# A change to a kernel

A Trainium2 kernel in raw Bass. Each change is traced through the code before it is run; then its result is given, and at the end why.

## The inputs

The reference program's inputs, by name, type and shape:

~~~text
x: float32 [625, 768]
src: int32 [20625]
dst: int32 [20625]
L0_gnn_W: float32 [768, 768]
L0_gnn_b: float32 [768]
L0_mix_W_qkv: float32 [768, 2304]
L0_mix_W_proj: float32 [768, 768]
L0_mix_b_proj: float32 [768]
L0_mix_proj_mat: float32 [266, 64]
L0_ffn_gate_w: float32 [768, 16]
L0_ffn_gate_b: float32 [16]
L0_ffn_fc1_w: float32 [16, 768, 1536]
L0_ffn_fc1_b: float32 [16, 1536]
L0_ffn_ln_w: float32 [16, 1536]
L0_ffn_ln_b: float32 [16, 1536]
L0_ffn_fc2_w: float32 [16, 1536, 768]
L0_ffn_fc2_b: float32 [16, 768]
~~~

## The kernel

This version passes the check below. Parts that the changes do not touch are left out, as marked.

~~~python
import math
from contextlib import ExitStack
import concourse.bass as bass
from concourse import mybir
F32 = mybir.dt.float32
F32R = mybir.dt.float32r
BF16 = mybir.dt.bfloat16
F16 = mybir.dt.float16
I32 = mybir.dt.int32
U32 = mybir.dt.uint32
ALU = mybir.AluOpType
ACT = mybir.ActivationFunctionType
AX = mybir.AxisListType
N, D = 625, 768
# ... lines 15 to 27 stand in the diff
H, HD, M = 12, 64, 266
# ... lines 29 to 31 left out
MC = 112
LR = 96
E, F = 16, 1536
# ... lines 35 to 41 left out
ROUND = 12582912.0
# ... lines 43 to 45 left out
TSPLIT = [(0, 320), (320, N)]
WIDE = 100
# ... lines 48 to 57 stand in the diff
    def __call__(self, ins):
# ... lines 59 to 73 left out
        link(dve.scalar_tensor_tensor(out=y, in0=tmp, scalar=1.5, in1=y, op0=ALU.subtract, op1=ALU.mult))
def gps_kernel(nc, x, src, dst, gnn_w, gnn_b, w_qkv, w_proj, b_proj, proj_mat, gate_w, gate_b,
# ... lines 76 to 78 left out
    with ctx:
        base0 = (nc.sbuf_base + 31) // 32 * 32
        def at(name, offset, shape, dt=F32):
            return nc.alloc_sbuf_tensor_at(name, shape, dt, offset=base0 + offset)
# ... lines 83 to 99 left out
        SMALL = LOOP + 30720 + 3104
# ... lines 101 to 117 left out
        xn = at("xn", 162560, [TP, NT, D])
        xhi = at("xhi", 88832, [128, C, N + 1], F32R)
        xlo = at("xlo", 73728, [128, C, N + 1], F32R)
        ao = at("ao", 88832, [TP, NT, D])
# ... lines 122 to 127 left out
        vext = at("vext", 134400, [TP, NT, H, HD + 1])
        adj = at("adj", 132128, [TP, BUCKETS * TP])
# ... lines 130 to 147 stand in the diff
        def mid(name, shape, dt=F32):
            nonlocal m0
            size = 2 if dt in (BF16, F16) else 4
# ... lines 151 to 163 stand in the diff
        etcmp = mid("etcmp", [128, 2, BUCKETS])
# ... lines 165 to 185 left out
        member = rt("member", [TP, NT, E], BF16)
# ... lines 187 to 204 left out
        s0 = SMALL
# ... lines 206 to 211 left out
        assert SMALL >= 184320 + NT * D * 4
# ... lines 213 to 223 stand in the diff
        lnst = at("lnst", s0 + 1472, [TP, NT, 2, 6])
        lnmv = at("lnmv", s0 + 1728, [TP, NT, 2])
        lnrs = at("lnrs", s0 + 1792, [TP, 5, NT])
        sel2 = at("sel2", s0 + 3488, [128, WIDE + 10])
        diag = at("diag", s0 + 2496, [TAILS, H])
# ... lines 229 to 236 stand in the diff
        shared = small("shared", [128, NT, 2], I32)
# ... lines 238 to 249 left out
        ones = small("ones", [128, WIDE])
        assert base0 + s0 <= nc.sbuf_usable_end, (base0 + s0, nc.sbuf_usable_end)
        banks = ctx.enter_context(nc.psum_tensor("banks", [128, 8 * 512], F32))
        bank = [banks[:, 512 * b:512 * b + 512] for b in range(8)]
# ... lines 254 to 256 left out
        def sem(name):
            return ctx.enter_context(nc.semaphore(name))
        plan, uses, turn = {}, [0] * 8, 0
        def groups(keys, banks):
            nonlocal turn
            for key in keys:
                b = banks[turn % len(banks)]
                turn += 1
                uses[b] += 1
                plan[key] = (b, uses[b])
        R3, R8 = [5, 6, 7], list(range(8))
        T8 = [("c", c) for c in range(C)] + [("l", 0), ("l", 4)]
        groups([("pt", 0)], R3)
        groups([("xt",) + k for k in T8], R3)
# ... lines 271 to 303 left out
            turn = before_o
# ... lines 305 to 312 stand in the diff
                groups([(name, i, s)], [banks[s]])
# ... lines 314 to 334 left out
        def filled(last, key):
            last.then_inc(full[plan[key][0]], 1)
# ... lines 337 to 340 left out
        def emptied(ins, key):
            ins.then_inc(free[plan[key][0]], 1)
        def sems(names):
            return [sem(n) for n in names.split()]
        ld_x = [sem(f"ld_x{i}") for i in range(NT)]
        ld_idx, ld_bias, ld_proj, ld_gate, ld_ln, ld_wp, ld_eb, ld_gb, ld_table, ld_edges, ld_offs, ld_bf = sems(
# ... lines 347 to 349 left out
        st_padrow, st_pad, st_slot, st_epad, st_offs, st_bias = sems(
            "st_padrow st_pad st_slot st_epad st_offs st_bias")
# ... lines 352 to 360 stand in the diff
        gate_pad, shared_rows, shared_ok, xt_zero = sems("gate_pad shared_rows shared_ok xt_zero")
        x1_ok, xn2_ok, pad_ok, sc_ok, ex_ok, member_ok, slots_ok, btab_ok = sems(
# ... lines 363 to 365 left out
        w1_hi, w2_hi, w1_lo, w2_lo, w1_lo_pool, w2_lo_pool, w1_used, w2_used = sems(
            "w1_hi w2_hi w1_lo w2_lo w1_lo_pool w2_lo_pool w1_used w2_used")
        gidx_ok, gathered, x_turned, xthi_ok, xtlo_ok = sems("gidx_ok gathered x_turned xthi_ok xtlo_ok")
        fc1_ok, gelu_ok, ln_own, ln_ok, h_turned, v_scaled, hthi_ok, htlo_ok = sems(
            "fc1_ok gelu_ok ln_own ln_ok h_turned v_scaled hthi_ok htlo_ok")
        fc2_ok, y_ok, sidx_ok, scattered = sems("fc2_ok y_ok sidx_ok scattered")
        def done(eng, key):
            b, n = plan[key]
            eng.wait_ge(full[b], n)
# ... lines 375 to 392 stand in the diff
                if kind == "c":
# ... lines 394 to 399 left out
        def all_turned(eng, name):
            for kind, k in T8:
                taken(eng, (name, kind, k))
# ... lines 403 to 410 left out
        def split_low(dve, name, s):
            dve.wait_ge(half_hi, HALVES.index((name, s)) + 1)
            dve.tensor_tensor(wlow[name][:, :, 384 * s:384 * s + 384], wraw[name][:, :, 384 * s:384 * s + 384],
                              high_half(name, s)[:, :, :].bitcast(F32), ALU.subtract).then_inc(half_lo, 1)
# ... lines 415 to 453 left out
            return lambda eng, second, e: split_lo(eng, second, e, units)
# ... lines 455 to 462 stand in the diff
            sp.dma_start(wraw["h"][:, :, :], gnn_w.rearrange("(c p) n -> p c n", c=C)).then_inc(ld_w["h"], 16)
# ... lines 464 to 467 left out
            sp.wait_ge(epad_ok, 1)
            sp.dma_start(edge_dram.rearrange("(p w) a -> p w a", p=128), epad[:, :, :].bitcast(I32)).then_inc(st_epad, 16)
# ... lines 470 to 476 stand in the diff
            sp.wait_ge(bias_ok, 1)
# ... lines 478 to 480 left out
            for i in range(NT):
                for a, b in ((0, 112), (112, TP)):
                    sp.dma_start(xs[a:b, i, :], x[TP * i + a:TP * i + b, :]).then_inc(ld_x[i], 16)
# ... lines 484 to 545 left out
                load_first(j)
# ... lines 547 to 552 stand in the diff
            pool.memset(ident[:, :], 0.0)
# ... lines 554 to 570 left out
            pool.memset(sel2[0:64, 10:11], 0.5).then_inc(const_ok, 1)
            pool.wait_ge(const_ok, 2)
            pool.memset(sel2[64:128, 11:12], 0.5).then_inc(const_ok, 1)
            pool.wait_ge(const_ok, 3)
# ... lines 575 to 593 stand in the diff
            pool.affine_select(out=eye[:, :], in_=eye[:, :], compare_op=ALU.not_equal, fill=1.0, base=4 * TP,
                               pattern=[[-1, 8 * TP]], channel_multiplier=1).then_inc(eye_ok, 1)
# ... lines 596 to 598 left out
            pool.tensor_tensor(bias2[:, 0, :], bias2[:, 0, :], bias2[:, 1, :], ALU.add).then_inc(x_biased, 1)
            pool.wait_ge(x_biased, 1)
# ... lines 601 to 639 left out
            def gather(b):
# ... lines 641 to 643 left out
                pool.indirect_dma_start(out=xg[:, :], out_offset=None, in_=xn2_dram,
                                        in_offset=bass.IndirectOffsetOnAxis(ap=gidx[:, 0:1], axis=0)).then_inc(gathered, 16)
# ... lines 646 to 710 left out
        def _(dve):
            link = Chain(dve, dve_own)
            def norm(rows, to, p, own):
                width = rows.shape[-1]
                step = 512 if width % 512 == 0 else 384
                parts = width // step
# ... lines 717 to 722 left out
                return dve.tensor_scalar(to, rows, mv[0:p, 0:1], rs[0:p, 3:4], ALU.subtract, ALU.mult)
# ... lines 724 to 730 stand in the diff
            dve.scalar_tensor_tensor(out=epair[:, :, :].rearrange("p k a -> p a k"), in0=eq[:, :, :], scalar=-float(TP), in1=ef[:, :, :],
# ... lines 732 to 736 left out
            link(last)
# ... lines 738 to 744 stand in the diff
                dve.tensor_copy(etot[:, 0:1], elast[:, 0:1])
                dve.tensor_tensor(etot[:, 1:BUCKETS], elast[:, 1:BUCKETS], elast[:, 0:BUCKETS - 1], ALU.subtract).then_inc(etot_ok, 1)
            def edge_slots():
                ps = read(dve, ("er", 0))
                link(dve.tensor_scalar(etiles[:, :], ps[:, 32:32 + BUCKETS], 1.0 / 128, 127.0 / 128 - 0.5 + 0.5 / 128, ALU.mult, ALU.add))
# ... lines 750 to 776 stand in the diff
                region, quarter, at_column = eregion[:, 0, :], eregion[:, 1, :], eregion[:, 2, :]
# ... lines 778 to 783 left out
                dve.tensor_copy(eoffs[:, :], at_column).then_inc(eoffs_ok, 1)
            def split_biases():
                dve.wait_ge(ld_bf, 32)
                link(dve.tensor_copy(bias_s[:, 0, :], bias_f[:, :]))
                link(dve.tensor_tensor(bias_f[:, :], bias_f[:, :], bias_s[:, 0, :], ALU.subtract))
# ... lines 789 to 800 stand in the diff
                    ins = dve.bn_stats(lnst[:, i, n, :], xs[:, i, 384 * n:384 * n + 384])
                return ins
            def x_lower(kind, k):
                dve.wait_ge(xhi_ok, T8.index((kind, k)) + 1)
                ps = bank[plan[("xt", kind, k)][0]]
                if kind == "c":
                    ins = dve.tensor_tensor(xlo[:, k, 0:4 * TP], ps[:, 0:4 * TP], xhi[:, k, 0:4 * TP].bitcast(F32), ALU.subtract)
                else:
                    n = min(C, k + 4) - k
                    ins = dve.tensor_tensor(xlo[:, k:k + n, 4 * TP:N], ps[:, 0:n * TP].rearrange("p (c t) -> p c t", t=TP),
                                            xhi[:, k:k + n, 4 * TP:N].bitcast(F32), ALU.subtract)
                emptied(ins, ("xt", kind, k))
# ... lines 813 to 818 left out
            link(last)
# ... lines 820 to 840 stand in the diff
                    taken(dve, (name, o, s))
                if n == C + 1:
                    done(dve, ("sqk", 0))
                elif n >= 2:
                    dve.wait_ge(sq_used, n - 1 if n <= C else n - 2)
                of = kt if name == "k" else qt
                dve.tensor_tensor(sq[:, n % 2, :], of[:, o, :], of[:, o, :], ALU.mult).then_inc(sq_ok, 1)
# ... lines 848 to 855 left out
            for i in range(NT):
                taken(dve, ("ddk", i, H - 1))
# ... lines 858 to 884 stand in the diff
                for h in (2 * p, 2 * p + 1):
# ... lines 886 to 888 left out
                dve.tensor_tensor(nbias[:, 3, n:n + 2], nbias[:, 3, n:n + 2], nbias[:, 1, n:n + 2],
                                  ALU.subtract).then_inc(qbias_ok, 1)
# ... lines 891 to 914 left out
            for i in range(NT):
                for p in range(H // 2):
                    for r in AHEAD[p] if i + 1 < NT else ():
# ... lines 918 to 926 stand in the diff
                        sums = ps[0:TP, 0:6 * (HD + 1)].rearrange("p (h d) -> p h d", h=6)
                        link(dve.reciprocal(rden[:, g, :], sums[:, :, HD]))
# ... lines 929 to 953 stand in the diff
            rsqrt(dve, link, dinv[:, 3, :], dinv[:, 0, :], 0.0, dinv[:, 1, :], dinv[:, 2, :])
            for i in range(NT):
                done(dve, ("h", i, 1))
                taken(dve, ("h", i, 0))
                taken(dve, ("h", i, 1))
# ... lines 959 to 967 stand in the diff
            split_lo(dve, False, 0, range(2, C))
            def x1_and_norm(i):
                for s in range(2):
                    ps = read(dve, ("gnn", i, s))
                    part = xs[:, i, 384 * s:384 * s + 384]
# ... lines 973 to 1118 left out
        def _(act):
            for m in range(3):
                rows = min(MC, M - MC * m)
                for half in range(2):
                    act.dma_start(prow[0:rows, m, HD * half:HD * half + HD],
                                  proj_mat[MC * m:MC * m + rows, :]).then_inc(ld_proj, 16)
            for n, of in enumerate((ln_w, ln_b)):
                act.dma_start(lnrow[:, 2 * n:2 * n + 2, :],
                              of.rearrange("(t e) (c p) -> (e c) t p", t=2, c=FC)).then_inc(ld_ln, 16)
            ps = read(act, ("pt", 0))
            emptied(act.activation(projt[:, :], ps[:, 0:M], ACT.Copy), ("pt", 0))
# ... lines 1130 to 1136 stand in the diff
            for n, (kind, k) in enumerate(T8):
                ps = read(act, ("xt", kind, k))
                if kind == "c":
                    act.activation(xhi[:, k, 0:4 * TP], ps[:, 0:4 * TP], ACT.Copy).then_inc(xhi_ok, 1)
# ... lines 1141 to 1150 left out
            def take_rows(name, i, s):
# ... lines 1152 to 1154 left out
                else:
# ... lines 1156 to 1163 stand in the diff
            for s in range(2):
# ... lines 1165 to 1176 left out
            def copy_keys(i):
# ... lines 1178 to 1206 stand in the diff
                    n = H * i + h
# ... lines 1208 to 1240 left out
            for n in range(0, COUNT_BANKS, 2):
                width = min(4, BUCKETS - 4 * n) * TP
# ... lines 1243 to 1345 left out
        def _(pe):
            pe.wait_ge(const_ok, 3)
            pe.wait_ge(ld_proj, 96)
            ps = fill(pe, ("pt", 0))
            for m in range(3):
# ... lines 1351 to 1363 stand in the diff
                ps = fill(pe, key) if first else bank[plan[key][0]]
# ... lines 1365 to 1370 left out
                    last.then_inc(sq_used, 1)
# ... lines 1372 to 1378 stand in the diff
                for s in range(2):
# ... lines 1380 to 1385 stand in the diff
                            for k, (a, w) in enumerate(((xhi, hi[:, c, :]), (xhi, lo[:, c, 384 * s:384 * s + 384]), (xlo, hi[:, c, :]))):
                                last = pe.matmul(ps[0:TP, 0:384], a[:, c, t], w, start=c == 0 and k == 0,
                                                 stop=c == C - 1 and k == 2)
                        filled(last, (name, i, s))
                        if NT * s + i in after:
                            after[NT * s + i]()
            def columns_times(name, o, squares=None):
# ... lines 1393 to 1396 left out
                for s, (a, b) in enumerate(TSPLIT):
                    ps = fill(pe, (name, o, s))
                    for c in range(C):
# ... lines 1400 to 1402 left out
                                             start=c == 0 and k == 0, stop=c == C - 1 and k == 2)
# ... lines 1404 to 1410 stand in the diff
            def project(name, of, i, h):
# ... lines 1412 to 1484 left out
            for i in range(NT):
# ... lines 1486 to 1502 stand in the diff
                    if t % OFFSETS == 0:
# ... lines 1504 to 1529 stand in the diff
            for o in range(NT):
                for b in range(NT):
# ... lines 1532 to 1546 stand in the diff
            def turn_xn2(i):
# ... lines 1548 to 1614 left out
            def places():
# ... lines 1616 to 1625 stand in the diff
            pe.wait_ge(sel_ok, 4)
# ... lines 1627 to 1670 left out
def kernel(**inputs):
# ... lines 1672 to 1683 left out
    edge_dram = nc.dram_tensor("edge_dram", (128 * ET_TILES, 2), I32, kind="Internal").ap()
# ... lines 1685 to 1690 left out
~~~

## The check

Each version is built for the chip and then run in the instruction-level simulator with its race detector on. The run must end, and the outputs must be finite and agree with the reference within bounds. A version can fail by a data race, a semaphore race, a deadlock, NaN or inf, wrong values, a read of memory that it has not written, or a refusal by the build. The simulator fills memory that was never written with NaN and refuses most reads of bytes that still belong to an earlier tile.

## Change 1, to the kernel above

~~~diff
--- before.py
+++ after.py
@@ -15,13 +15,16 @@
 TP, NT = 125, 5
 C = D // 128
 EDGES = 20625
-ET = EDGES // TP
+ET = (EDGES + 127) // 128
+REST = EDGES - 128 * (ET - 1)
 BUCKETS = NT * NT
 ET_TILES = (EDGES + BUCKETS * 127) // 128
-RING = 48
+BATCH, RING = 8, 5
+BATCHES = (ET_TILES + BATCH - 1) // BATCH
 EDGE_RANGE = 32768.0
 IN_FLIGHT = 8
-ONES_AT, MAX_AT = 16, 76
+MAX_AT = 62
+HALVES_OF_EDGES = [(0, ET // 2), (ET // 2, ET)]
 OFFSETS = 16
 REGION = [512 * (r // 4) + TP * (r % 4) for r in range(BUCKETS)]
 COUNT_BANKS = (BUCKETS + 3) // 4
@@ -48,10 +51,12 @@
 GATE = 96
 GATES_TOGETHER = NT - 1
 FIXED = NT - 1
-TILES_BESIDE = 7 * C
+FIRST_BESIDE, LAST_BESIDE = 3, 8
 HALVES = [("h", 0), ("h", 1), ("v", 0), ("v", 1), ("k", 0), ("k", 1), ("q", 0), ("q", 1)]
 POOL_W1 = 0
 END_TURN_AT = 6
+def tiles_before(n):
+    return ET_TILES * max(0, min(n, LAST_BESIDE) - FIRST_BESIDE) // (LAST_BESIDE - FIRST_BESIDE)
 class Chain:
     def __init__(self, eng, sem, base=0):
         self.eng, self.sem, self.base, self.n = eng, sem, base, 0
@@ -130,18 +135,19 @@
         hrow = at("hrow", 168448, [TP, NT, D])
         wp = at("wp", 150016, [128, C, D])
         xs = at("xs", 184320, [TP, NT, D])
-        ohs = at("ohs", 0, [128, RING, 128], BF16)
-        ohd = at("ohd", 12288, [128, RING, 128], BF16)
+        oh = at("oh", 0, [128, RING, TP, 2 * BATCH], BF16)
+        iota_r = at("iota_r", 20000, [128, TP, 2 * BATCH], F16)
         etab = at("etab", 24576, [128, ET_TILES, 2])
+        ecode = at("ecode", 35008, [128, BATCHES * BATCH, 2], F16)
         eye = at("eye", 26080, [TP, 8 * TP], BF16)
         offs = at("offs", 28096, [1, ET_TILES], I32)
         bias2 = at("bias2", 28864, [TP, 2, D], F32)
         padrow = at("padrow", 28864, [1, D])
         iota_n = at("iota_n", 183808, [128, TP], F16)
         sq = at("sq", 193536, [128, 2, N])
-        ehot = at("ehot", 104192, [TP, BUCKETS, ET], BF16)
-        erun = at("erun", 150016, [TP, BUCKETS, ET], BF16)
-        epos = at("epos", 36864, [TP, BUCKETS, ET])
+        ehot = at("ehot", 104192, [128, BUCKETS, ET], BF16)
+        erun = at("erun", 150016, [128, BUCKETS, ET], BF16)
+        epos = at("epos", 36864, [128, BUCKETS, ET])
         bias_f = at("bias_f", 53376, [128, (F + D) // 8])
         bias_s = at("bias_s", 36864, [128, 3, (F + D) // 8], BF16)
         m0 = 112448
@@ -151,13 +157,13 @@
             t = at(name, m0, shape, dt)
             m0 += (math.prod(shape[1:]) * size + 31) // 32 * 32
             return t
-        ebucket = mid("ebucket", [TP, ET], F16)
-        evalue = mid("evalue", [TP, ET])
-        ebase = mid("ebase", [TP, ET])
-        equo = mid("equo", [TP, ET])
+        ebucket = mid("ebucket", [128, ET], F16)
+        evalue = mid("evalue", [128, ET])
+        ebase = mid("ebase", [128, ET])
+        equo = mid("equo", [128, ET])
         epad = mid("epad", [128, ET_TILES, 2])
-        elast = mid("elast", [TP, BUCKETS])
-        etot = mid("etot", [TP, BUCKETS], BF16)
+        elast = mid("elast", [128, BUCKETS])
+        etot = mid("etot", [128, BUCKETS], BF16)
         etiles = mid("etiles", [128, BUCKETS])
         eend = mid("eend", [128, BUCKETS])
         efrom = mid("efrom", [128, BUCKETS])
@@ -213,11 +219,11 @@
         ident = small("ident", [128, 128])
         lnwb = small("lnwb", [128, 2, E, FC])
         lnw, lnb = lnwb[:, 0, :, :], lnwb[:, 1, :, :]
-        src_i = at("src_i", s0, [TP, 2, ET], I32)
-        ef = at("ef", s0 + 1344, [TP, 2, ET])
-        eq = at("eq", s0 + 2688, [TP, 2, ET])
-        epair = at("epair", s0, [TP, ET, 2])
-        eslot = at("eslot", s0 + 1344, [TP, ET], U32)
+        src_i = at("src_i", s0, [128, 2, ET], I32)
+        ef = at("ef", s0 + 1344, [128, 2, ET])
+        eq = at("eq", s0 + 2688, [128, 2, ET])
+        epair = at("epair", s0, [128, ET, 2])
+        eslot = at("eslot", s0 + 1344, [128, ET], U32)
         bsplit = small("bsplit", [128, F + D], BF16)
         projt = at("projt", s0, [128, M])
         nbias = at("nbias", s0 + 1472, [TP, 4, 60])
@@ -229,8 +235,8 @@
         dinv = at("dinv", s0 + 2752, [TP, 5, NT])
         kmax = at("kmax", s0 + 2880, [128, 4])
         rden = at("rden", s0 + 2592, [TP, 2, 6])
-        prefix = at("prefix", s0 + 2944, [TP, 128], BF16)
-        onesb = at("onesb", s0 + 3200, [TP, 128], BF16)
+        prefix = at("prefix", s0 + 2944, [128, 128], BF16)
+        onesb = at("onesb", s0 + 3200, [128, 128], BF16)
         kmax5 = at("kmax5", s0 + 3456, [TP, 5])
         s0 += 4096
         table = small("table", [128, TW, 2], I32)
@@ -305,8 +311,8 @@
         turn = 0
         groups([("at",) + k for k in T8], R8)
         for n in range(2 * NT):
-            groups([("pj", n // 2, n % 2)], [0 if n == 2 * NT - 2 else 7])
-            if n == 2 * NT - 3:
+            groups([("pj", n // 2, n % 2)], [6 if n == 1 else 0 if n == 2 * NT - 1 else 7])
+            if n == 2 * NT - 2:
                 groups([("deg", 0)], [1])
         def two(name, i, banks):
             for s in range(2):
@@ -352,9 +358,9 @@
         st_edges = [sem(f"st_edges{n}") for n in range(IN_FLIGHT)]
         ld_w = {name: sem(f"ld_w_{name}") for name in "hvkq"}
         const_ok, route_const, sel_ok, dve_own, passed = sems("const_ok route_const sel_ok dve_own passed")
-        iota_ok, norm_ok, xn_ok, xhi_ok, x_biased, h_scaled = sems("iota_ok norm_ok xn_ok xhi_ok x_biased h_scaled")
-        epad_ok, etot_ok, eslot_ok, eoffs_ok, bias_ok, eye_ok, oh_ready, oh_free, counted, adj_ok = sems(
-            "epad_ok etot_ok eslot_ok eoffs_ok bias_ok eye_ok oh_ready oh_free counted adj_ok")
+        iota_ok, norm_ok, xn_ok, xn_dve, xhi_ok, x_biased, h_scaled = sems("iota_ok norm_ok xn_ok xn_dve xhi_ok x_biased h_scaled")
+        edge_pad, iota_r_ok, epad_ok, etot_ok, eslot_ok, eoffs_ok, bias_ok, eye_ok, oh_ready, oh_free, counted, adj_ok = sems(
+            "edge_pad iota_r_ok epad_ok etot_ok eslot_ok eoffs_ok bias_ok eye_ok oh_ready oh_free counted adj_ok")
         half_hi, half_lo, vones_ok, sq_ok, sq_used, kmax_ok, kall_ok, kbias_ok, kexp_ok, k1_ok = sems(
             "half_hi half_lo vones_ok sq_ok sq_used kmax_ok kall_ok kbias_ok kexp_ok k1_ok")
         qbias_ok, q1_ok, q1t_used, bsplit_zero = sems("qbias_ok q1_ok q1t_used bsplit_zero")
@@ -375,18 +381,17 @@
         def taken(eng, key):
             b, n = plan[key]
             eng.wait_ge(free[b], n)
-        def turn_tokens(pe, name, rows, ready, per_tile, after=lambda n: None):
-            for n, (kind, k) in enumerate(T8):
+        def turn_tokens(pe, name, rows, ready):
+            for kind, k in T8:
                 ps = fill(pe, (name, kind, k))
                 if kind == "c":
                     todo = [(k, i, i) for i in range(4)]
                 else:
                     todo = [(c, 4, c - k) for c in range(k, min(C, k + 4))]
                 for c, i, place in todo:
-                    pe.wait_ge(ready, per_tile * (i + 1))
+                    ready(i)
                     last = pe.transpose(ps[:, place * TP:(place + 1) * TP], rows[:, i, 128 * c:128 * c + 128], ident[0:TP, 0:TP])
                 filled(last, (name, kind, k))
-                after(n)
         def take_turned(act, name, to):
             for kind, k in T8:
                 ps = read(act, (name, kind, k))
@@ -455,8 +460,11 @@
         block = ctx.enter_context(nc.Block())
         @block.sync
         def _(sp):
-            sp.dma_start(src_i[:, 0, :], src.rearrange("(p k) -> p k", p=TP)).then_inc(ld_idx, 16)
-            sp.dma_start(src_i[:, 1, :], dst.rearrange("(p k) -> p k", p=TP)).then_inc(ld_idx, 16)
+            for n, of in enumerate((src, dst)):
+                sp.dma_start(src_i[:, n, 0:ET - 1], of[0:128 * (ET - 1)].rearrange("(p k) -> p k", p=128)).then_inc(ld_idx, 16)
+            sp.wait_ge(edge_pad, 1)
+            for n, of in enumerate((src, dst)):
+                sp.dma_start(src_i[0:REST, n, ET - 1:ET], of[128 * (ET - 1):EDGES].rearrange("(p k) -> p k", p=REST)).then_inc(ld_idx, 16)
             for i in range(NT):
                 for a, b in ((0, 112), (112, TP)):
                     sp.dma_start(xs[a:b, i, :], x[TP * i + a:TP * i + b, :]).then_inc(ld_x[i], 16)
@@ -470,7 +478,7 @@
             sp.dma_start(bias_f[:, 0:F // 8], fc1_b.rearrange("e (j c) -> (e j) c", j=8)).then_inc(ld_bf, 16)
             sp.dma_start(bias_f[:, F // 8:], fc2_b.rearrange("e (j c) -> (e j) c", j=8)).then_inc(ld_bf, 16)
             done(sp, ("xt", "l", 4))
-            sp.wait_ge(eslot_ok, 1)
+            sp.wait_ge(eslot_ok, 2)
             load_qkv("q", 0)
             sp.wait_ge(eoffs_ok, 1)
             sp.dma_start(region_dram.rearrange("(p w) -> p w", p=128), eoffs[:, :]).then_inc(st_offs, 16)
@@ -547,6 +555,7 @@
             load_second(nb)
         @block.gpsimd
         def _(pool):
+            pool.memset(src_i[:, :, ET - 1:ET], -1000).then_inc(edge_pad, 1)
             pool.iota(iota_i[:, :], [[1, TP]], base=0, channel_multiplier=0)
             pool.iota(etile_i[:, :], [[1, 2]], base=0, channel_multiplier=2).then_inc(iota_ok, 1)
             pool.memset(epad[:, :, :], -1.0).then_inc(epad_ok, 1)
@@ -575,19 +584,19 @@
             pool.affine_select(out=diag[:, :], in_=diag[:, :], compare_op=ALU.is_ge, fill=0.0, base=TAIL - 1,
                                pattern=[[TAIL, H]], channel_multiplier=-1).then_inc(const_ok, 1)
             pool.wait_ge(const_ok, 4)
-            pool.wait_ge(eslot_ok, 1)
             pool.wait_ge(st_epad, 16)
             for k in range(ET):
-                if k == ONES_AT:
-                    done(pool, ("h", NT - 1, 1))
-                    pool.memset(vext[:, :, :, HD:HD + 1], 1.0).then_inc(vones_ok, 1)
+                for n, (a, b) in enumerate(HALVES_OF_EDGES):
+                    if k == a:
+                        pool.wait_ge(eslot_ok, n + 1)
                 if k == MAX_AT:
                     pool.wait_ge(kmax_ok, 1)
                     pool.partition_all_reduce(kmax[0:TP, 1:2], kmax[0:TP, 0:1], TP, RMAX).then_inc(kall_ok, 1)
                 if k >= IN_FLIGHT:
                     pool.wait_ge(st_edges[k % IN_FLIGHT], 16 * (k // IN_FLIGHT))
-                pool.indirect_dma_start(out=edge_dram, out_offset=bass.IndirectOffsetOnAxis(ap=eslot[:, k:k + 1], axis=0),
-                                        in_=epair[:, k, :].bitcast(I32), in_offset=None).then_inc(st_edges[k % IN_FLIGHT], 16)
+                rows = 128 if k < ET - 1 else REST
+                pool.indirect_dma_start(out=edge_dram, out_offset=bass.IndirectOffsetOnAxis(ap=eslot[0:rows, k:k + 1], axis=0),
+                                        in_=epair[0:rows, k, :].bitcast(I32), in_offset=None).then_inc(st_edges[k % IN_FLIGHT], 16)
             done(pool, ("kv", H - 1))
             pool.memset(eye[:, :], 0.0).then_inc(eye_ok, 1)
             pool.wait_ge(eye_ok, 1)
@@ -724,7 +733,7 @@
             dve.wait_ge(iota_ok, 1)
             dve.tensor_copy(iota_n[:, :], iota_i[:, :])
             dve.tensor_copy(etile[:, :], etile_i[:, :])
-            dve.wait_ge(ld_idx, 32)
+            dve.wait_ge(ld_idx, 64)
             link(dve.tensor_copy(ef[:, :, :], src_i[:, :, :]))
             link(dve.tensor_scalar(eq[:, :, :], ef[:, :, :], 1.0 / TP, 0.5 / TP - 0.5, ALU.mult, ALU.add))
             link(dve.tensor_scalar(eq[:, :, :], eq[:, :, :], ROUND, ROUND, ALU.add, ALU.subtract))
@@ -738,7 +747,7 @@
             def run(a, b):
                 hot = ehot[:, a:b, :].rearrange("p b k -> p (b k)")
                 return dve.tensor_tensor_scan(erun[:, a:b, :].rearrange("p b k -> p (b k)"),
-                                              ones[0:TP, 0:1].broadcast_to([TP, (b - a) * ET]), hot,
+                                              ones[:, 0:1].broadcast_to([128, (b - a) * ET]), hot,
                                               0.0 if a == 0 else erun[:, a - 1, ET - 1:ET], ALU.mult, ALU.add)
             def bucket_totals():
                 link(dve.tensor_copy(elast[:, :], erun[:, :, ET - 1]))
@@ -750,27 +759,26 @@
                 link(dve.tensor_scalar(etiles[:, :], etiles[:, :], ROUND, ROUND, ALU.add, ALU.subtract))
                 link(dve.tensor_tensor_scan(eend[:, :], ones[:, 0:BUCKETS], etiles[:, :], 0.0, ALU.mult, ALU.add))
                 link(dve.tensor_tensor(efrom[:, :], eend[:, :], etiles[:, :], ALU.subtract))
-                emptied(dve.scalar_tensor_tensor(out=efrom[0:TP, :], in0=efrom[0:TP, :], scalar=EDGE_RANGE, in1=ps[0:TP, 0:BUCKETS],
+                emptied(dve.scalar_tensor_tensor(out=efrom[:, :], in0=efrom[:, :], scalar=EDGE_RANGE, in1=ps[:, 0:BUCKETS],
                                                  op0=ALU.mult, op1=ALU.add), ("er", 0))
                 taken(dve, ("er", 0))
-                link(dve.tensor_tensor(efrom[0:TP, 1:BUCKETS], efrom[0:TP, 1:BUCKETS], elast[:, 0:BUCKETS - 1], ALU.subtract))
-                for b in range(BUCKETS):
-                    last = dve.scalar_tensor_tensor(out=epos[:, b, :], in0=erun[:, b, :], scalar=efrom[0:TP, b:b + 1], in1=ehot[:, b, :],
+                link(dve.tensor_tensor(efrom[:, 1:BUCKETS], efrom[:, 1:BUCKETS], elast[:, 0:BUCKETS - 1], ALU.subtract))
+            def slots_of(a, b):
+                for n in range(BUCKETS):
+                    last = dve.scalar_tensor_tensor(out=epos[:, n, a:b], in0=erun[:, n, a:b], scalar=efrom[:, n:n + 1], in1=ehot[:, n, a:b],
                                                     op0=ALU.add, op1=ALU.mult)
                 link(last)
-                link(dve.tensor_reduce(evalue[:, :], epos[:, :, :].rearrange("p b k -> p k b"), AX.X, ALU.add))
-                link(dve.tensor_scalar(ebase[:, :], evalue[:, :], 1.0 / EDGE_RANGE, -0.5 - 0.5 / EDGE_RANGE, ALU.mult, ALU.add))
-                link(dve.tensor_scalar(ebase[:, :], ebase[:, :], ROUND, ROUND, ALU.add, ALU.subtract))
-                link(dve.scalar_tensor_tensor(out=evalue[:, :], in0=ebase[:, :], scalar=-EDGE_RANGE, in1=evalue[:, :],
-                                              op0=ALU.mult, op1=ALU.add))
-                link(dve.tensor_scalar(equo[:, :], evalue[:, :], 1.0 / 128, -0.5 - 0.5 / 128, ALU.mult, ALU.add))
-                link(dve.tensor_scalar(equo[:, :], equo[:, :], ROUND, ROUND, ALU.add, ALU.subtract))
-                link(dve.scalar_tensor_tensor(out=ebase[:, :], in0=equo[:, :], scalar=1.0 - 128 * ET_TILES, in1=ebase[:, :],
-                                              op0=ALU.mult, op1=ALU.add))
-                link(dve.scalar_tensor_tensor(out=evalue[:, :], in0=evalue[:, :], scalar=float(ET_TILES), in1=ebase[:, :],
-                                              op0=ALU.mult, op1=ALU.add))
-                link(dve.tensor_scalar(evalue[:, :], evalue[:, :], -float(ET_TILES), None, ALU.add))
-                dve.tensor_copy(eslot[:, :], evalue[:, :]).then_inc(eslot_ok, 1)
+                value, base_of, quo_of = evalue[:, a:b], ebase[:, a:b], equo[:, a:b]
+                link(dve.tensor_reduce(value, epos[:, :, a:b].rearrange("p b k -> p k b"), AX.X, ALU.add))
+                link(dve.tensor_scalar(base_of, value, 1.0 / EDGE_RANGE, -0.5 - 0.5 / EDGE_RANGE, ALU.mult, ALU.add))
+                link(dve.tensor_scalar(base_of, base_of, ROUND, ROUND, ALU.add, ALU.subtract))
+                link(dve.scalar_tensor_tensor(out=value, in0=base_of, scalar=-EDGE_RANGE, in1=value, op0=ALU.mult, op1=ALU.add))
+                link(dve.tensor_scalar(quo_of, value, 1.0 / 128, -0.5 - 0.5 / 128, ALU.mult, ALU.add))
+                link(dve.tensor_scalar(quo_of, quo_of, ROUND, ROUND, ALU.add, ALU.subtract))
+                link(dve.scalar_tensor_tensor(out=base_of, in0=quo_of, scalar=1.0 - 128 * ET_TILES, in1=base_of, op0=ALU.mult, op1=ALU.add))
+                link(dve.scalar_tensor_tensor(out=value, in0=value, scalar=float(ET_TILES), in1=base_of, op0=ALU.mult, op1=ALU.add))
+                link(dve.tensor_scalar(value, value, -float(ET_TILES), 0.0, ALU.add, ALU.max))
+                dve.tensor_copy(eslot[:, a:b], value).then_inc(eslot_ok, 1)
             def tile_regions():
                 link(dve.tensor_tensor(etcmp[:, :, :], eend[:, :].unsqueeze(1).broadcast_to([128, 2, BUCKETS]),
                                        etile[:, :].unsqueeze(2).broadcast_to([128, 2, BUCKETS]), ALU.is_le))
@@ -789,12 +797,12 @@
                 link(dve.tensor_copy(bias_s[:, 1, :], bias_f[:, :]))
                 link(dve.tensor_tensor(bias_f[:, :], bias_f[:, :], bias_s[:, 1, :], ALU.subtract))
                 dve.tensor_copy(bias_s[:, 2, :], bias_f[:, :]).then_inc(bias_ok, 1)
-            def one_hots(a, b):
-                for t in range(a, b):
-                    if t >= RING:
-                        dve.wait_ge(oh_free, t - RING + 1)
-                    dve.tensor_scalar(ohs[:, t % RING, 0:TP], iota_n[:, :], etab[:, t, 0:1], None, ALU.is_equal)
-                    dve.tensor_scalar(ohd[:, t % RING, 0:TP], iota_n[:, :], etab[:, t, 1:2], None, ALU.is_equal).then_inc(oh_ready, 1)
+            def one_hots(n):
+                if n >= RING:
+                    dve.wait_ge(oh_free, n - RING + 1)
+                codes = ecode[:, BATCH * n:BATCH * n + BATCH, :].rearrange("p t c -> p (t c)")
+                dve.tensor_tensor(oh[:, n % RING, :, :], iota_r[:, :, :], codes.unsqueeze(1).broadcast_to([128, TP, 2 * BATCH]),
+                                  ALU.is_equal).then_inc(oh_ready, 1)
             def x_stats(i):
                 dve.wait_ge(ld_x[i], 32)
                 for n in range(2):
@@ -820,21 +828,30 @@
             rsqrt(dve, link, lnrs[:, 3, :], lnmv[:, :, 1], LN_EPS, lnrs[:, 1, :], lnrs[:, 2, :])
             dve.scalar_tensor_tensor(out=lnrs[:, 4, :], in0=lnmv[:, :, 0], scalar=-1.0, in1=lnrs[:, 3, :],
                                      op0=ALU.mult, op1=ALU.mult).then_inc(norm_ok, 1)
+            dve.wait_ge(norm_ok, 1)
+            for i in (1, 3):
+                dve.tensor_scalar(xn[:, i, :], xs[:, i, :], lnrs[:, 3, i:i + 1], lnrs[:, 4, i:i + 1], ALU.mult, ALU.add).then_inc(xn_dve, 1)
             dve.wait_ge(const_ok, 1)
-            link(run(0, BUCKETS // 2))
-            for n, (kind, k) in enumerate(T8):
+            link(run(0, 8))
+            for kind, k in T8[:C]:
                 x_lower(kind, k)
             split_low(dve, "h", 0)
-            link(run(BUCKETS // 2, BUCKETS))
+            for kind, k in T8[C:]:
+                x_lower(kind, k)
+            link(run(8, BUCKETS))
             bucket_totals()
             split_low(dve, "h", 1)
             edge_slots()
+            slots_of(*HALVES_OF_EDGES[0])
             split_low(dve, "v", 0)
+            slots_of(*HALVES_OF_EDGES[1])
             tile_regions()
             split_biases()
             split_low(dve, "v", 1)
             split_low(dve, "k", 0)
             split_low(dve, "k", 1)
+            done(dve, ("h", NT - 1, 1))
+            dve.memset(vext[:, :, :, HD:HD + 1], 1.0).then_inc(vones_ok, 1)
             def square(name, o):
                 n = o if name == "k" else C + o
                 for s in range(2):
@@ -858,27 +875,27 @@
                 last = dve.tensor_reduce(kmax5[:, i:i + 1], kfeat[:, i, :, :], AX.XY, ALU.max)
             link(last)
             dve.tensor_reduce(kmax[0:TP, 0:1], kmax5[:, :], AX.X, ALU.max).then_inc(kmax_ok, 1)
-            split_low(dve, "q", 1)
-            square("q", 0)
             squares_to(("sqk", 0), 0)
             dve.wait_ge(kall_ok, 1)
             taken(dve, ("sqk", 0))
             dve.tensor_scalar(nbias[:, 2, :], nbias[:, 0, :], -1.0, kmax[0:TP, 1:2], ALU.mult, ALU.subtract).then_inc(kbias_ok, 1)
+            square("q", 0)
+            split_low(dve, "q", 1)
             ratio = 1.0 / math.sqrt(M)
             def k_features(i):
                 dve.wait_ge(kexp_ok, i + 1)
                 main = kfeat[:, i, :, 0:MAIN]
                 dve.tensor_scalar(main, main, FEAT_EPS, ratio, ALU.add, ALU.mult)
                 dve.tensor_scalar(ktail[:, i, :, :], kfeat[:, i, :, MAIN:M], FEAT_EPS, ratio, ALU.add, ALU.mult).then_inc(k1_ok, 1)
+            k_features(0)
             square("q", 1)
-            k_features(0)
             k_features(1)
             square("q", 2)
             k_features(2)
+            k_features(3)
             square("q", 3)
-            k_features(3)
+            k_features(4)
             square("q", 4)
-            k_features(4)
             square("q", 5)
             def q_bias(i, p):
                 n = H * i + 2 * p
@@ -918,9 +935,6 @@
                         q_bias(i + 1, r)
                     if p in (2, 4) and i + 1 < NT:
                         q_features(i + 1, p // 4)
-                    if i == NT - 1 and p in (0, 1):
-                        dve.wait_ge(ld_edges, 16)
-                        one_hots(9 * p, 9 * p + 9)
                     if p % 3 == 2:
                         g = p // 3
                         ps = read(dve, ("o", i, g))
@@ -929,25 +943,32 @@
                         emptied(dve.tensor_tensor(
                             ao[:, i, 384 * g:384 * g + 384].rearrange("p (h d) -> p h d", h=6), sums[:, :, 0:HD],
                             rden[:, g, :].unsqueeze(2).broadcast_to([TP, 6, HD]), ALU.mult), ("o", i, g))
-            one_hots(18, RING)
+            dve.tensor_copy(iota_r[:, :, :], iota_n[:, :].unsqueeze(2).broadcast_to([128, TP, 2 * BATCH])).then_inc(iota_r_ok, 1)
+            dve.memset(ecode[:, ET_TILES:, :], -1.0)
             def add_projection(i, s):
                 ps = read(dve, ("pj", i, s))
                 dve.wait_ge(x_biased, i + 2)
                 part = xs[:, i, 384 * s:384 * s + 384]
                 emptied(dve.tensor_tensor(part, ps[0:TP, 0:384], part, ALU.add), ("pj", i, s))
-            done_tiles = RING
-            for n in range(7):
-                upto = min(ET_TILES, RING + (ET_TILES - RING) * (n + 1) // 7 + 3)
-                one_hots(done_tiles, upto)
-                done_tiles = upto
-                if n < 6:
+            for n in range(FIRST_BESIDE):
+                add_projection(n // 2, n % 2)
+            dve.wait_ge(ld_edges, 16)
+            dve.tensor_copy(ecode[:, 0:ET_TILES, :], etab[:, :, :]).then_inc(iota_r_ok, 1)
+            dve.wait_ge(iota_r_ok, 2)
+            made = 0
+            for n in range(FIRST_BESIDE, LAST_BESIDE):
+                upto = min(BATCHES, RING + tiles_before(n + 1) // BATCH)
+                for batch in range(made, upto):
+                    one_hots(batch)
+                made = upto
+                if n < LAST_BESIDE - 1:
                     add_projection(n // 2, n % 2)
             dve.wait_ge(counted, 1)
             for n in range(1, COUNT_BANKS, 2):
                 width = min(4, BUCKETS - 4 * n) * TP
                 dve.tensor_copy(adj[:, 4 * TP * n:4 * TP * n + width], bank[n][0:TP, 0:width]).then_inc(adj_ok, 1)
-            add_projection(3, 0)
-            add_projection(3, 1)
+            for n in range(LAST_BESIDE - 1, 2 * NT - 1):
+                add_projection(n // 2, n % 2)
             ps = read(dve, ("deg", 0))
             emptied(dve.tensor_copy(dinv[:, 0, :], ps[0:TP, 0:WIDE * NT].rearrange("p (i x) -> p i x", x=WIDE)[:, :, 0]), ("deg", 0))
             taken(dve, ("deg", 0))
@@ -959,9 +980,8 @@
                 if i == 0:
                     all_turned(dve, "at")
                 dve.tensor_scalar(hs[:, i, :], hrow[:, i, :], dinv[:, 3, i:i + 1], None, ALU.mult).then_inc(h_scaled, 1)
+            add_projection(4, 1)
             split_lo(dve, False, 0, range(2))
-            add_projection(4, 0)
-            add_projection(4, 1)
             for s in range(2):
                 for i in range(NT):
                     taken(dve, ("pj", i, s))
@@ -1130,7 +1150,7 @@
             act.wait_ge(const_ok, 1)
             act.activation(xhi[:, :, N], xpad[:, :], ACT.Copy)
             act.wait_ge(norm_ok, 1)
-            for i in range(NT):
+            for i in (0, 2, 4):
                 act.wait_ge(ld_x[i], 32)
                 act.activation(xn[:, i, :], xs[:, i, :], ACT.Identity, scale=lnrs[:, 3, i:i + 1],
                                bias=lnrs[:, 4, i:i + 1]).then_inc(xn_ok, 1)
@@ -1156,8 +1176,9 @@
                     ins = act.activation(vext[:, i, 6 * s:6 * s + 6, 0:HD],
                                          ps[0:TP, 0:384].rearrange("p (h d) -> p h d", d=HD), ACT.Copy)
                 emptied(ins, (name, i, s))
-            def take_columns(name, o):
-                for s, (a, b) in enumerate(TSPLIT):
+            def take_columns(name, o, parts=(0, 1)):
+                for s in parts:
+                    a, b = TSPLIT[s]
                     ps = read(act, (name, o, s))
                     to = kt if name == "k" else qt
                     emptied(act.activation(to[:, o, a:b], ps[:, 0:b - a], ACT.Copy, scale=HD ** -0.25), (name, o, s))
@@ -1178,29 +1199,36 @@
                 for h in range(H):
                     ps = read(act, ("ddk", i, h))
                     emptied(act.activation(kfeat[:, i, h, :], ps[0:TP, 0:M], ACT.Copy), ("ddk", i, h))
-            def exp_keys(i):
+            def exp_keys(i, part=None):
                 act.wait_ge(kbias_ok, 1)
-                for h in range(H):
+                for h in range(H) if part is None else range(6 * part, 6 * part + 6):
                     n = H * i + h
                     last = act.activation(kfeat[:, i, h, :], kfeat[:, i, h, :], ACT.Exp, bias=nbias[:, 2, n:n + 1])
-                last.then_inc(kexp_ok, 1)
+                if part != 0:
+                    last.then_inc(kexp_ok, 1)
             act.wait_ge(st_bias, 32)
             for i in range(NT):
                 copy_keys(i)
-            take_columns("q", 0)
             for i in range(NT):
                 taken(act, ("ddk", i, H - 1))
             act.wait_ge(sq_ok, C)
             split_high(act, "q", 1)
-            take_columns("q", 1)
+            take_columns("q", 0)
             exp_keys(0)
-            exp_keys(1)
-            take_columns("q", 2)
-            exp_keys(2)
-            take_columns("q", 3)
+            take_columns("q", 1, (0,))
+            exp_keys(1, 0)
+            take_columns("q", 1, (1,))
+            exp_keys(1, 1)
+            exp_keys(2, 0)
+            take_columns("q", 2, (0,))
+            exp_keys(2, 1)
+            take_columns("q", 2, (1,))
             exp_keys(3)
+            take_columns("q", 3, (0,))
+            exp_keys(4, 0)
+            take_columns("q", 3, (1,))
+            exp_keys(4, 1)
             take_columns("q", 4)
-            exp_keys(4)
             take_columns("q", 5)
             def q_exp(i, p):
                 for h in (2 * p, 2 * p + 1):
@@ -1351,13 +1379,14 @@
                 rows = min(MC, M - MC * m)
                 last = pe.transpose(ps[:, MC * m:MC * m + rows], prow[0:rows, m, :], ident[0:rows, 0:rows])
             filled(last, ("pt", 0))
-            turn_tokens(pe, "xt", xn, xn_ok, 1)
+            turn_tokens(pe, "xt", xn, lambda i: pe.wait_ge(xn_dve, (i + 1) // 2) if i % 2 else pe.wait_ge(xn_ok, i // 2 + 1))
             pe.wait_ge(ld_ln, 32)
             ps = fill(pe, ("lt", 0))
             for m in range(4):
                 last = pe.transpose(ps[:, LR * m:LR * m + LR], lnrow[:, m, :], ident[0:LR, 0:LR])
             filled(last, ("lt", 0))
-            all_turned(pe, "xt")
+            for kind, k in T8[:C]:
+                taken(pe, ("xt", kind, k))
             def half_square(name, o, i):
                 key, n = (("sqk", 0), o) if name == "k" else (("sqq", 0), C + o)
                 first, last_one = o == 0 and i == 0, o == C - 1 and i == NT - 1
@@ -1372,7 +1401,7 @@
             def bucket_ranks():
                 pe.wait_ge(etot_ok, 1)
                 ps = fill(pe, ("er", 0))
-                pe.matmul(ps[0:TP, 0:BUCKETS], prefix[:, 0:TP], etot[:, :], start=True, stop=True)
+                pe.matmul(ps[:, 0:BUCKETS], prefix[:, :], etot[:, :], start=True, stop=True)
                 filled(pe.matmul(ps[:, 32:32 + BUCKETS], onesb[:, :], etot[:, :], start=True, stop=True), ("er", 0))
             def rows_times(name, after={}):
                 lo = wlow[name]
@@ -1380,6 +1409,8 @@
                     wait_half(pe, name, s)
                     hi = high_half(name, s)
                     for i in range(NT):
+                        if name == "h" and s == 0 and i == NT - 1:
+                            all_turned(pe, "xt")
                         ps = fill(pe, (name, i, s))
                         t = slice(TP * i, TP * i + TP)
                         for c in range(C):
@@ -1404,7 +1435,7 @@
                         if squares and s == 1 and c < NT:
                             half_square(*squares, c)
                     filled(last, (name, o, s))
-            rows_times("h", {2: bucket_ranks})
+            rows_times("h", {1: bucket_ranks})
             rows_times("v")
             for o in range(C):
                 columns_times("k", o, ("k", o - 1) if o else None)
@@ -1486,17 +1517,19 @@
                 for g in range(2):
                     taken(pe, ("o", i, g))
             pe.wait_ge(const_ok, 3)
-            turn_tokens(pe, "at", ao, const_ok, 0)
+            turn_tokens(pe, "at", ao, lambda i: None)
             all_turned(pe, "at")
             pe.wait_ge(ld_wp, 16)
-            pe.wait_ge(ld_offs, 16)
-            pe.wait_ge(eye_ok, 2)
-            for n in range(COUNT_BANKS):
-                width = min(4, BUCKETS - 4 * n) * TP
-                own = [j for j in range(4) if (4 * n + j) % (NT + 1) == 0 and 4 * n + j < BUCKETS]
-                a = TP * (4 - own[0]) if own else 0
-                pe.matmul(bank[n][0:TP, 0:width], eye[:, 4 * TP:5 * TP], eye[:, a:a + width], start=True, stop=False,
-                          skip_group_check=True)
+            def counts_begin():
+                pe.wait_ge(ld_offs, 16)
+                pe.wait_ge(eye_ok, 2)
+                taken(pe, ("pj", 0, 1))
+                for n in range(COUNT_BANKS):
+                    width = min(4, BUCKETS - 4 * n) * TP
+                    own = [j for j in range(4) if (4 * n + j) % (NT + 1) == 0 and 4 * n + j < BUCKETS]
+                    a = TP * (4 - own[0]) if own else 0
+                    pe.matmul(bank[n][0:TP, 0:width], eye[:, 4 * TP:5 * TP], eye[:, a:a + width], start=True, stop=False,
+                              skip_group_check=True)
             where = []
             def count(a, b):
                 for t in range(a, b):
@@ -1504,26 +1537,30 @@
                         where[:] = nc.values_load_multi_w_load_instructions(
                             offs[0:1, t:min(t + OFFSETS, ET_TILES)], engines=[mybir.EngineType.PE], min_val=0, max_val=REGION[-1],
                             skip_runtime_bounds_check_because="the table holds a region's column, and regions are capped at the last")[1]
-                    pe.wait_ge(oh_ready, t + 1)
-                    last = pe.matmul(banks[0:TP, bass.ds(where[t % OFFSETS], TP)], ohs[:, t % RING, 0:TP], ohd[:, t % RING, 0:TP],
+                    pe.wait_ge(oh_ready, t // BATCH + 1)
+                    made, k = oh[:, t // BATCH % RING, :, :], 2 * (t % BATCH)
+                    last = pe.matmul(banks[0:TP, bass.ds(where[t % OFFSETS], TP)], made[:, :, k], made[:, :, k + 1],
                                      start=False, stop=t == ET_TILES - 1, skip_group_check=True)
-                    last.then_inc(oh_free, 1)
+                    if t % BATCH == BATCH - 1:
+                        last.then_inc(oh_free, 1)
                 if b == ET_TILES:
                     last_count = pe.matmul(bank[COUNT_BANKS - 1][0:TP, 0:TP], eye[:, 4 * TP:5 * TP], eye[:, 0:TP], start=False, stop=True,
                                            skip_group_check=True)
                     last_count.then_inc(counted, 1)
             def project_out(n):
                 i, s = n // 2, n % 2
+                if n == FIRST_BESIDE:
+                    counts_begin()
                 ps = fill(pe, ("pj", i, s))
                 for c in range(C):
                     last = pe.matmul(ps[0:TP, 0:384], aot[:, c, TP * i:TP * i + TP], wp[:, c, 384 * s:384 * s + 384],
                                      start=c == 0, stop=c == C - 1)
                     if c == C - 1:
                         filled(last, ("pj", i, s))
-                    m = C * n + c
-                    if m < TILES_BESIDE:
-                        count(ET_TILES * m // TILES_BESIDE, ET_TILES * (m + 1) // TILES_BESIDE)
-            for n in range(2 * NT - 2):
+                    if FIRST_BESIDE <= n < LAST_BESIDE:
+                        tiles = tiles_before(n + 1) - tiles_before(n)
+                        count(tiles_before(n) + tiles * c // C, tiles_before(n) + tiles * (c + 1) // C)
+            for n in range(2 * NT - 1):
                 project_out(n)
             pe.wait_ge(adj_ok, COUNT_BANKS)
             ps = fill(pe, ("deg", 0))
@@ -1532,15 +1569,14 @@
                     last = pe.matmul(ps[0:TP, WIDE * o:WIDE * o + WIDE], adj[:, TP * (NT * b + o):TP * (NT * b + o) + TP], ones[0:TP, :],
                                      start=b == 0, stop=b == NT - 1)
             filled(last, ("deg", 0))
-            project_out(2 * NT - 2)
             project_out(2 * NT - 1)
-            pe.wait_ge(h_scaled, NT)
             pe.wait_ge(ld_gate, 16)
             pe.wait_ge(gate_pad, 1)
             def messages(i):
                 for s in range(2):
                     ps = fill(pe, ("gnn", i, s))
                     for b in range(NT):
+                        pe.wait_ge(h_scaled, b + 1)
                         last = pe.matmul(ps[0:TP, 0:384], adj[:, TP * (NT * b + i):TP * (NT * b + i) + TP], hs[:, b, 384 * s:384 * s + 384],
                                          start=b == 0, stop=b == NT - 1)
                     filled(last, ("gnn", i, s))
@@ -1616,10 +1652,10 @@
                 pe.wait_ge(member_ok, 1)
                 pe.wait_ge(y_ok, 2)
                 ps = fill(pe, ("cnt", 0))
-                filled(pe.matmul(ps[:, 0:NT * E], onesb[:, :], member[:, :, :].rearrange("p i e -> p (i e)"),
+                filled(pe.matmul(ps[:, 0:NT * E], onesb[0:TP, :], member[:, :, :].rearrange("p i e -> p (i e)"),
                                  start=True, stop=True), ("cnt", 0))
                 ps = fill(pe, ("pos", 0))
-                filled(pe.matmul(ps[0:TP, 0:NT * E], prefix[:, 0:TP], member[:, :, :].rearrange("p i e -> p (i e)"),
+                filled(pe.matmul(ps[0:TP, 0:NT * E], prefix[0:TP, 0:TP], member[:, :, :].rearrange("p i e -> p (i e)"),
                                  start=True, stop=True), ("pos", 0))
             for s in range(2):
                 taken(pe, ("gnn", 2, s))
~~~

### Trace

1. Hunks in order.
- Constants: ET=162, REST=17, BATCHES=24, RING=5 batches of 8 tiles; ET_TILES stays 185.
- Buffers: `oh`, `iota_r`, `ecode` added; edge buffers, `prefix`, `onesb` grow from 125 to 128 partitions.
- Plan: `pj` banks 7, 6, 7 … 7, 0; `deg` (bank 1) after n=8.
- Semaphores: `xn_dve`, `edge_pad`, `iota_r_ok`.
- `turn_tokens` takes a `ready` function.
- SP loads indices in four DMAs; `eslot_ok` is waited at 2.
- Pool: pad memset, scatters in halves, `vext` ones removed.
- DVE: 128-row edge code, `slots_of`, batched one-hots, `xn` rows 1 and 3, `vext` ones, reordered squares and projections.
- ACT: `xn` rows 0, 2, 4; q columns and key exps interleaved.
- PE: later `l` wait, `bucket_ranks` at 1, counts beside n=3..7, `h_scaled` per block.

2. Space. `oh` is 5·125·16·2=20000 bytes, ending where `iota_r` starts; that takes 4000, to 24000, below `etab` at 24576. `etab` ends at 24576+1480=26056, below `eye` at 26080. `ecode` is 192·2·2=768, so 35008 to 35776; `bias2` ends at 28864+6144=35008 exactly. `epos` ends at 36864+16200=53064, `ehot` at 112292 (`mid` begins at 112448). `src_i` needs 1296 of 1344; `eq` ends at 3984, inside the 4608 bytes of `bsplit`. Every printed neighbour clears.

3. Are all pad cells written? The first DMAs fill columns 0..160 with 128·161=20608 indices; the last pair fill 17 rows of column 161 after `sp.wait_ge(edge_pad, 1)`. Rows 17..127 hold -1000 from the Pool memset. DVE waits for 64, four times 16, so only the full total passes. The pad quotient is round(-8.496) = -8, a negative bucket under a bucket code built from the two quotients, so no column 0..24 should match; the `ehot` lines are left out.

4. A pad's `evalue` is 0: base -1, value 32768, quotient 255, final 32768·185 - 255·23679 - 1 - 185 = 23749, beyond 23680 rows. Could it scatter out of bounds? The last scatter uses `eslot[0:rows, …]` with rows=REST=17, so those slots are never sent.

5. Numbers: `erun` runs to at most 162 per partition and `etot` to 162, both exact in bf16 below 256. `prefix[:, :]` with K=128 and M=128 is legal. Its fill lines are left out, but the alloc is widened under the same name. The second `start=True` in the `er` bank clears only bits, and nothing accumulates there.

6. `xn` split: `ready(1)` waits `xn_dve` 1, `ready(3)` waits 2; `ready(0,2,4)` wait `xn_ok` 1, 2, 3. Producers give exactly 2 and 3. DVE waits `norm_ok` before its scalar reads, which a same-engine read needs. Any further `xn_ok` waiter is not printed.

7. Does DVE's new order stall the `xt` banks? From R3 after `pt`: c0 in 6, c1 in 7, c2 in 5, c3 in 6, c4 in 7, c5 in 5, l0 in 6, l4 in 7. l0 and l4 need c3 and c4 freed, both before `split_low(dve, "h", 0)`. PE blocks 0..3 read columns 0..499, covered by the six `taken`; block 4 calls `all_turned`. No cycle.

8. `bucket_ranks` now waits `etot_ok` after h row 1. `bucket_totals` needs only x_lower, `split_low` h 0 and the runs, none fed by h products. The plan position of `er` is left out; a move by one fill matters only if neighbours share a bank.

9. Slots: the halves are 0..80 and 81..161. Pool waits `eslot_ok` 1 at k=0 and 2 at k=81. DVE writes `eslot[:, 81:162]` while DMAs read columns below 81, disjoint bytes. MAX_AT=62 waits `kmax_ok`, which no scatter feeds. SP's q load now waits for 2. Other reusers of `erun` or `ehot` bytes stand in lines not printed.

10. `vext` ones: the removed Pool block held `done(pool, ("h", NT - 1, 1))`; DVE has the same wait before its memset and still gives `vones_ok` one increment. h needs only `split_low` h 1, earlier in DVE's queue.

11. K and q phase. DVE asks for `sqk` before `square("q", 0)` and `split_low` q 1. Could `sqk` need q 1? `half_square` for k reads only squares of k; its last call is in left-out code, and q column 0 lies in half 0. ACT takes q 0 before `exp_keys(0)`, so DVE's square q 0 follows without waiting on exp. Middle trip: ACT's take of q 3 part 1 needs square q 2, queued before `k_features(2)`; `k_features(4)` needs `kexp_ok` 5, raised after that take. `exp_keys` with part 0 raises nothing, so five increments in all.

12. Ring. `tiles_before` gives 0, 37, 74, 111, 148, 185. DVE's `upto` is 9, 14, 18, 23, 24. First trip: batch 8 needs `oh_free` 4, tile 31, inside PE's 0..36. Middle: batch 17 needs 13, tile 103, below 111. Last: batch 23 needs 19, tile 151, in n=7. PE's tile 36 needs batch 4, made without a wait; tile 73 needs batch 9, made after `add_projection(1, 1)`, whose `filled` precedes the counting of its last c. Tile 184 is in batch 23, which no one waits to be freed.

13. Do tiles match codes? `made[:, :, k]` with k=2·(t%8) selects source and k+1 destination, as `(t c)` lays out. Codes 0..124 and -1 are exact in fp16. Columns 185..191 are memset before the copy whose increment is waited, `dve.wait_ge(iota_r_ok, 2)`; the Vector queue is strict FIFO by the Trainium skill, with completion waited on the later one.

14. Banks. Counts occupy 0..6; pj n=1 uses bank 6, and `taken(pe, ("pj", 0, 1))` precedes `counts_begin`'s matmuls. The `at` banks were freed by `all_turned`. n=8 uses bank 7 after DVE frees n=7, which follows `counted`. `deg` in bank 1 and n=9 in bank 0 follow `pe.wait_ge(adj_ok, COUNT_BANKS)`. The `start=True` identity product clears each count bank once; within bank 7 each projection begins after its predecessor is drained, so no open group loses its bits.

15. Tail: `messages` waits `h_scaled` b+1 before block b; increments come in DVE order. `add_projection(4, 1)` is after scaling, which needs no n=9 product.

16. Is `iota_r` written too early, without `ld_edges`? It follows DVE's read of `("o", 4, 1)`, so PE has finished attention; old `ohd` bytes there were written at the same point. `ecode`'s gap has no printed tenant; `aot`'s address is left out.

17. No printed line yields a fault. The riskiest new accesses are bank 6 and the reused one-hot ring, closed by `taken(pe, ("pj", 0, 1))` and `dve.wait_ge(oh_free, n - RING + 1)`. Remaining doubt lies in unprinted waits that the second `eslot_ok` half might require; a race there would be the likeliest failure. The forecast is a pass.

Verdict before the run: it passes the check (chance of passing: 77 in 100).

### Result

The version passed the check. It also gave the right result on a Trainium2 chip.

## Why change 1 passed

A near version deadlocked:

~~~text
DeadlockException: Deadlock detected!
simulate(): machine quiescent with 19 timeline(s) still parked — deadlock:
  core 0 I-1286: parked on SemWait { wait: SyncWait { sync_type: semaphore, id: 100, ant_name: Some("full0"), wait_mode: sem_ge_imm, wait_value: Some(21), wait_reg: None }, receive_overhead_ns: 35 }
  core 0 I-2345: parked on SemWait { wait: SyncWait { sync_type: semaphore, id: 182, ant_name: Some("oh_free"), wait_mode: sem_ge_imm, wait_value: Some(5), wait_reg: None }, receive_overhead_ns: 7 }
[cut]
~~~

From that version to this one:

~~~diff
--- before.py
+++ after.py
@@ -958,5 +958,5 @@
             made = 0
             for n in range(FIRST_BESIDE, LAST_BESIDE):
-                upto = min(BATCHES, RING + (tiles_before(n + 1) + BATCH - 1) // BATCH)
+                upto = min(BATCHES, RING + tiles_before(n + 1) // BATCH)
                 for batch in range(made, upto):
                     one_hots(batch)
~~~

The change holds at the one-hot ring, where the Vector queue makes batches ahead of the tensor engine's counting. `one_hots(n)` waits `oh_free` for `n - RING + 1`, and the tensor engine raises `oh_free` only after a batch's eighth tile. Beside projection 3 it counts tiles 0..36, so it raises `oh_free` four times.

`upto = min(BATCHES, RING + tiles_before(n + 1) // BATCH)` gives 5 + 4 = 9 there. The last batch made is 8, which needs 4. The other limits hold: 14, 18, 23, 24 need 9, 13, 18, 19 frees, reached at tiles 71, 103, 143, 151, all counted by then.

The near version rounds up: 5 + 5 = 10. Batch 9 then needs 5, that is tile 39, which is counted only beside projection 4. That projection's bank 7 is freed by `add_projection(1, 1)`, queued behind `one_hots(9)`. The message shows that wait: `oh_free`, wait_value 5. The other printed wait, `full0` at 21, is likely held up downstream; the tensor engine's own wait is not among the printed lines.

The rule, from the code: a producer may run ahead only by the ring plus wholly consumed batches.

The trace in hindsight. The forecast was right. Step 12 decided it: its limits 9, 14, 18, 23, 24 recount, and it tied batch 9 to `add_projection(1, 1)`, the link that closes the near version's cycle. It did not test the limits at 14 and 23; they need 9 and 18 frees, at tiles 71 and 143, below 74 and 148. Step 17's quoted `oh_free` wait keeps a ring slot from being overwritten; the rounding down in `upto` is what keeps that wait satisfiable.

Steps 3, 5, 6, 8, 9, 11 and 16 rested partly on left-out lines; for the check, the pass settles the doubts about the `er` bank, other `xn_ok` waiters, the second `eslot_ok` half and `aot`.

To carry over. When a ring moves from single tiles to batches, check at each step that the producer's lead counts only batches wholly consumed by then, if the consumer's next step needs something queued behind the producer's wait.
